# A change to a kernel

A Trainium2 kernel in raw Bass. Each change is traced through the code before it is run; then its result is given, and at the end why.

## The inputs

From the reference program:

~~~python
kernel_name = 'mk_flamingo_gated_d2_seqx_r8_0d108c'
~~~

The reference program's inputs, by name, type and shape:

~~~text
x: float32 [8, 128, 128]
ctx_512: float32 [8, 77, 64]
g_xattn: float32 [2]
g_ffn: float32 [2]
L0_xattn_Wq: float32 [128, 1024]
L0_xattn_Wk: float32 [64, 1024]
L0_xattn_Wv: float32 [64, 1024]
L0_xattn_Wo: float32 [1024, 128]
L0_xattn_bo: float32 [128]
L0_ffn_Wqkv: float32 [6, 128, 3072]
L0_ffn_q_scale: float32 [6, 64]
L0_ffn_k_scale: float32 [6, 64]
L0_ffn_Wo: float32 [6, 1024, 128]
L0_ffn_ln_g: float32 [6, 128]
L0_ffn_ln_b: float32 [6, 128]
L0_ffn_W1: float32 [6, 128, 682]
L0_ffn_b1: float32 [6, 682]
L0_ffn_W2: float32 [6, 341, 128]
L0_ffn_b2: float32 [6, 128]
L1_xattn_Wq: float32 [128, 128]
L1_xattn_bq: float32 [128]
L1_xattn_Wk: float32 [64, 128]
L1_xattn_bk: float32 [128]
L1_xattn_Wv: float32 [64, 128]
L1_xattn_bv: float32 [128]
L1_xattn_Wo: float32 [128, 128]
L1_xattn_bo: float32 [128]
L1_ffn_gate: float32 [128, 8]
L1_ffn_experts_w1: float32 [8, 128, 512]
L1_ffn_experts_w2: float32 [8, 512, 128]
L1_ffn_experts_w3: float32 [8, 128, 512]
~~~

## The kernel

This version passes the check below. Parts that the changes do not touch are left out, as marked.

~~~python
from contextlib import ExitStack
import numpy as np
import concourse.bass as bass
from concourse import mybir
F32 = mybir.dt.float32
F32R = mybir.dt.float32r
BF16 = mybir.dt.bfloat16
U32 = mybir.dt.uint32
ALU = mybir.AluOpType
ACT = mybir.ActivationFunctionType
AX = mybir.AxisListType
P = 128
B = 8
CTX = 77
CD = 64
H = 16
GH = 8
HD = 64
HC = 8
DEPTH = 6
F = 341
FC = (F + P - 1) // P
FR = F - (FC - 1) * P
E = 8
EH = 512
EC = EH // P
UNITS = 2 * B
# ... lines 28 to 30 left out
EPS = 1e-5
QKV = 3 * H * HD
CYCLES = UNITS * DEPTH // 4
A0 = 0
B0 = UNITS
C0 = UNITS * (1 + DEPTH)
def rotary_tables():
    half = np.arange(0, HD, 2, dtype=np.float32)
# ... lines 39 to 64 left out
def build(nc, t, out):
    ctx = ExitStack()
    with ctx:
        def sb(name, shape, dt=F32):
            return ctx.enter_context(nc.sbuf_tensor(name, shape, dt))
        def sem(name):
            return ctx.enter_context(nc.semaphore(name))
        ident = sb("ident", [P, P])
# ... lines 73 to 81 left out
        tgate = sb("tgate", [P, 4])
        bias_row = sb("bias_row", [P, 2, P])
        resid = sb("resid", [P, B, P])
        local = sb("local", [P, B, P])
        normed = sb("normed", [P, B, P])
        stats = sb("stats", [P, B, 6])
        moments = sb("moments", [P, B, 2])
        rstd = sb("rstd", [P, B])
# ... lines 90 to 101 left out
        xn_high, xn_low = (w[:, 4 * EH:6 * EH].rearrange("p (f n) -> p f n", f=2) for w in (w_high, w_low))
# ... lines 103 to 116 left out
        gate_w = sb("gate_w", [P, E])
# ... lines 118 to 120 left out
        x_parts = sb("x_parts", [P, 2, P], F32R)
# ... lines 122 to 124 left out
        safe_var = sb("safe_var", [P, B])
        minus_half = sb("minus_half", [P, 2 * GH])
# ... lines 127 to 133 left out
        ctx_stage = sb("ctx_stage", [P, 2, CTX])
        kc_t = sb("kc_t", [CD, 2, B * CTX])
        kc_heads = sb("kc_heads", [CD, 2, GH, CTX])
# ... lines 137 to 142 stand in the diff
        heads_out = sb("heads_out", [P, GH * HD])
        heads_t = sb("heads_t", [P, 4, P])
        pair_n = sb("pair_n", [P, 2, P])
# ... lines 146 to 153 left out
        silu = sb("silu", [P, 2, 4 * P])
# ... lines 155 to 162 left out
        ps = ctx.enter_context(nc.psum_tensor("ps", [P, 8, 512], F32))
        QK_BANK, S_BANK, T_BANK, V_BANK, O_BANK = 0, 2, 4, 6, 7
        LOADS = {"ident": 1, "const": 5, "x": 1, "ctx": 3, "wa": 4, "small": 4, "tab": 6, "wc": 8, "wqkv": 1, "wo_b": 1,
                 "ffn_in": 7, "ffn_out": 3, "up0": 2, "up1": 2, "down0": 1, "down1": 1}
        loaded = {n: sem("loaded_" + n) for n in LOADS}
        def landed(eng, name, times=1):
            eng.wait_ge(loaded[name], 16 * LOADS[name] * times)
        let_pass = sem("let_pass")
        def wait_alone(eng, semaphore, value):
            eng.wait_ge(semaphore, value)
            eng.sem_inc(let_pass, 1)
        const_ready = sem("const_ready")
        ones_ready = sem("ones_ready")
        tg_ready = sem("tg_ready")
        ln_var, sg_sb = sem("ln_var"), sem("sg_sb")
        prep_ps, prep_act, prep_dve = sem("prep_ps"), sem("prep_act"), sem("prep_dve")
        ln_stats, ln_mom, ln_rstd, ln_out = sem("ln_stats"), sem("ln_mom"), sem("ln_rstd"), sem("ln_out")
        resid_done = sem("resid_done")
        stage_ready = sem("stage_ready")
        stage_high = sem("stage_high")
        high_sb, low_sb, e_split = sem("high_sb"), sem("low_sb"), sem("e_split")
        xt_ps, xt_sb = sem("xt_ps"), sem("xt_sb")
        k_stage = sem("k_stage")
        qk_ps, v_ps, v_sb = sem("qk_ps"), sem("v_ps"), sem("v_sb")
        raw_sb, sq_sb, ss_sb, rn_sb, un_sb, rot_sb, ra_sb = (
            sem(n) for n in ("raw_sb", "sq_sb", "ss_sb", "rn_sb", "un_sb", "rot_sb", "ra_sb"))
        t_ps, t_sb = sem("t_ps"), sem("t_sb")
        s_ps, max_sb, sub_sb, p_sb = (sem(n) for n in ("s_ps", "max_sb", "sub_sb", "p_sb"))
        pt_ps, pt_sb, pv_ps, rs_sb, o_sb = (sem(n) for n in ("pt_ps", "pt_sb", "pv_ps", "rs_sb", "o_sb"))
        ot_ps, ot_sb, y_ps, y_sb = (sem(n) for n in ("ot_ps", "ot_sb", "y_ps", "y_sb"))
        sh_ps, sh_sb, fs_sb, fm_sb, fv_sb, fr_sb, fn_sb, fx_ps, fx_sb, fg_ps, fc_sb, fa_ps, fg_sb, fh_sb, fy_ps, fy_sb = (
# ... lines 194 to 199 stand in the diff
        table_back = sem("table_back")
        stored = sem("stored")
        def slots(eng, slot):
            def pair(b, lo, hi, nxt):
                for g in range(2):
                    slot(b, g, lambda d, g=g: lo <= g + d <= hi, nxt)
            pair(0, 0, 9, True)
            pair(1, -2, 9, True)
            with eng.Fori(2, B - 1) as b:
# ... lines 209 to 228 left out
        LN_C, LN_D = 2, 3
        block = ctx.enter_context(nc.Block())
        @block.sync
        def _(sp):
# ... lines 233 to 252 left out
            for k, name in enumerate(("L0_ffn_q_scale", "L0_ffn_k_scale")):
                rows = t[name].rearrange("l d -> (l d)").partition_broadcast(P).rearrange("p (l d) -> p l d", l=DEPTH)
                load(rot_tab[:, :, k, 0, :], rows, "tab")
                for a in range(2):
                    half = HD // 2
# ... lines 258 to 330 left out
            sp.wait_ge(ey_sb, 2 * E)
            sp.dma_start(out.rearrange("b s d -> s b d"), resid[:]).then_inc(stored, 16)
            sp.wait_ge(stored, 16)
        @block.tensor
        def _(pe):
            def prepare():
# ... lines 337 to 345 left out
                for b in range(B):
                    tr = pe.transpose(ps[:, 4 + b // 4, (b % 4) * CTX:(b % 4) * CTX + CTX],
                                      ctx_twice[:, b, :, :], ident[0:CTX, 0:CTX])
                tr.then_inc(prep_ps, 1)
                pe.wait_ge(prep_act, 2)
                for h in range(H):
                    r = slice(HD * (h % 2), HD * (h % 2) + HD)
                    pe.matmul(ps[:, 6 + h % 2, (h // 2) * CD:(h // 2) * CD + CD], wq_t[r, h // 2, :],
                              wkv_t[r, 0, h // 2, :], start=True, stop=True)
                for h in range(H):
                    r = slice(HD * (h % 2), HD * (h % 2) + HD)
                    mm = pe.matmul(ps[r, h // 8, (h // 2 % 4) * P:(h // 2 % 4) * P + P], wkv_t[r, 1, h // 2, :],
                                   wo_a[r, h // 2, :], start=True, stop=True)
                mm.then_inc(prep_ps, 1)
            def prepare_second():
                landed(pe, "wc")
                for g in range(2):
                    for k in range(2):
                        mm = pe.matmul(ps[0:CD, 2 + 2 * g + k, 0:4 * CTX], wkv_c[:, 0, g * CD:g * CD + CD],
                                       ctx_t[0:CD, 4 * k:4 * k + 4, :], start=True, stop=True)
                mm.then_inc(prep_ps, 1)
                for b in range(B):
                    mm = pe.matmul(ps[0:CTX, 6 + b // 4, (b % 4) * P:(b % 4) * P + P], ctx_t[0:CD, b, :],
                                   wkv_c[:, 1, :], start=True, stop=True)
                mm.then_inc(prep_ps, 1)
            def transpose_x(count, parts):
                pe.wait_ge(stage_ready, count)
                for k in range(parts):
                    src = x_stage[:] if parts == 1 else x_stages[:, k, :].bitcast(F32)
                    tr = pe.transpose(ps[:, T_BANK, k * P:k * P + P], src, ident[:])
# ... lines 376 to 393 left out
            def weigh_values(keys, width, value):
                for at in range(GH):
                    mm = pe.matmul(ps[:, V_BANK + at // 4, (at % 4) * width:(at % 4) * width + width],
                                   probs_t[0:keys, at, :], value(at), start=True, stop=True)
                mm.then_inc(pv_ps, 1)
            def cross_attention(kind, n0, b0):
                hd = HC if kind == "C" else HD
                def slot(b, g, has, nxt):
                    n = n0 + 2 * b + g
                    if has(0):
                        if g == 0:
                            pe.wait_ge(xt_sb, 2 * (b0 + b + 1))
                        if has(-2):
                            pe.wait_ge(t_sb, n - 1)
                        if has(-4):
                            pe.wait_ge(y_sb, n - 3)
                        if kind == "A":
                            for j in range(4):
                                h = g * GH + 2 * j
                                mm = pe.matmul(ps[:, QK_BANK + g, j * P:j * P + P], w_qk[:, h:h + 2, :], x_t[:],
                                               start=True, stop=True)
                        else:
                            mm = pe.matmul(ps[0:CD, QK_BANK + g, 0:P], wq_c[:, g * CD:g * CD + CD], x_t[:],
                                           start=True, stop=True)
                        mm.then_inc(t_ps, 1)
                    if has(-2):
                        pe.wait_ge(p_sb, n - 1)
                        if has(-3):
                            pe.wait_ge(pt_sb, n - 2)
                        transpose_probs(CTX)
                    if has(-3):
                        transpose_heads(n - 3, kind == "A")
                    if has(-1):
                        pe.wait_ge(t_sb, n)
                        pe.wait_ge(k_stage, n if kind == "A" else n - C0 + UNITS)
# ... lines 429 to 431 left out
                        for j in range(4):
                            for k in range(2):
                                r = slice(HD * k, HD * k + HD)
                                if kind == "A":
                                    mm = pe.matmul(ps[:, S_BANK + k, j * CTX:(j + 1) * CTX], qk_t[r, j, :],
                                                   ctx_stage[r, gs, :], start=True, stop=True)
                        if kind == "C":
                            for k in range(2):
                                mm = pe.matmul(ps[:, S_BANK + k, 0:4 * CTX], qk_t[0:CD, 0, :],
                                               kc_heads[:, gs, 4 * k:4 * k + 4, :], start=True, stop=True)
                        mm.then_inc(s_ps, 1)
                    if has(-3):
# ... lines 444 to 446 left out
                        if kind == "C":
                            mm = pe.matmul(o, heads_t[0:CD, 0, :], wo_c[:, gy, :], start=True, stop=True)
                        else:
                            for j in range(4):
                                mm = pe.matmul(o, heads_t[:, j, :], w_vo[:, 4 * gy + j, :], start=(j == 0), stop=(j == 3))
                        mm.then_inc(y_ps, 1)
# ... lines 453 to 468 left out
            def local_layers():
                def slot(c, s, has, ff, nxt, more):
# ... lines 471 to 530 left out
                    if has(-1):
# ... lines 532 to 539 left out
                        elif ff(-2):
                            done, each = ((fx_sb, 1), (fc_sb, 2), (fh_sb, FC))[s - 1]
# ... lines 542 to 544 left out
                        for j in range(4):
                            for k in range(2):
                                r = slice(HD * k, HD * k + HD)
                                mm = pe.matmul(ps[:, S_BANK + k, j * P:(j + 1) * P], qk_t[r, j, :], qk_t[r, 4 + j, :],
# ... lines 549 to 564 left out
                def feed_forward(c, s, ff):
                    if s == 0 and ff(-3):
# ... lines 567 to 569 left out
                        for b in range(2):
                            o = ps[:, S_BANK + 1, b * P:b * P + P]
                            for k in range(FC):
                                w = P if k < FC - 1 else FR + 1
                                mm = pe.matmul(o, pair_hid[0:w, k, b * P:b * P + P], w2_b[0:w, k, :],
                                               start=(k == 0), stop=(k == FC - 1))
                        mm.then_inc(fy_ps, 1)
# ... lines 577 to 579 left out
                    if s == 0:
                        pe.wait_ge(y_sb, B0 + 4 * (c - 1))
                        for b in range(2):
                            mm = pe.matmul(ps[:, S_BANK, b * CD:b * CD + CD], down[:],
                                           local[:, bass.ds(b_in + b, 1), CD:P], start=True, stop=True)
                        mm.then_inc(sh_ps, 1)
# ... lines 586 to 590 left out
                    if s >= 2:
                        off, ready = ((F, fg_ps), (0, fa_ps))[s - 2]
# ... lines 593 to 596 left out
                        for k in range(FC):
                            w = P if k < FC - 1 else FR
                            mm = pe.matmul(ps[0:w, S_BANK + k // 2, (k % 2) * 2 * P:(k % 2 + 1) * 2 * P],
                                           w1_b[:, off + k * P:off + k * P + w], pair_t[:], start=True, stop=True)
                        mm.then_inc(ready, 1)
# ... lines 602 to 622 stand in the diff
                            pe.wait_ge(eg_sb, q - 1)
                            pe.wait_ge(eh_sb, q - 1)
                        for j, done in enumerate((eg_ps, eu_ps)):
                            product(ps[:, 2 * j + c % 2, :], up_high[:, k, j, c * P:c * P + P],
                                    up_low[:, k, j, c * P:c * P + P], xn_high[:, hf, :], xn_low[:, hf, :])\
                                .then_inc(done, 1)
                def down_proj(e, k, hf, first):
                    s = 2 * e + hf
                    if hf == 0:
                        pe.wait_ge(loaded[f"down{k}"], (e - k) * 8 + 16)
                    pe.wait_ge(eh_sb, (s + 1) * EC)
                    if not first:
                        pe.wait_ge(ey_sb, s - 1)
                    for b in range(4):
                        for c in range(EC):
                            mm = pe.matmul(ps[:, 4 + hf, b * P:b * P + P], hidden[:, hf, c, b * P:b * P + P],
                                           w_down[:, k, c, :], start=(c == 0), stop=(c == EC - 1))
                    mm.then_inc(ey_ps, 1)
                def expert_pair(e, first, last):
                    for k in range(2):
                        for hf in range(2):
                            s = 2 * k + hf
                            if not (last and s == 3):
# ... lines 646 to 652 stand in the diff
                expert_pair(E - 2, False, True)
            prepare()
            pe.wait_ge(prep_act, 4)
            pe.wait_ge(prep_dve, 1)
            cross_attention("A", A0, 0)
            prepare_second()
            pe.wait_ge(prep_act, 6)
            pe.wait_ge(prep_dve, 3)
            pe.wait_ge(const_ready, 5)
            local_layers()
            cross_attention("C", C0, B + B * DEPTH)
            experts()
        @block.scalar
        def _(act):
            def prepare():
                landed(act, "small")
                act.activation(tgate[:], gates[:], ACT.Tanh).then_inc(tg_ready, 1)
# ... lines 670 to 680 left out
            def prepare_second():
                act.wait_ge(prep_ps, 3)
                landed(act, "wc")
                for g in range(2):
                    act.activation(kc_t[:, g, :].rearrange("p (a c) -> p a c", a=2),
                                   ps[0:CD, 2 + 2 * g:4 + 2 * g, 0:4 * CTX], ACT.Identity,
                                   bias=bqk_c[:, 1, g:g + 1]).then_inc(prep_act, 1)
            def upper_weights(l, g):
                act.wait_ge(loaded["wqkv"], 16 * l + 16)
                act.activation(weight_groups(w_high)[:, g], weight_groups(raw)[:, g], ACT.Copy).then_inc(high_sb, 1)
            def copy_x(count, shift):
# ... lines 692 to 694 left out
                dst = x_parts[:] if shift else x_t[:].unsqueeze(1)
# ... lines 696 to 717 left out
            def cross_attention(kind, n0, b0):
                def slot(b, g, has, nxt):
                    n = n0 + 2 * b + g
                    if has(-1):
                        act.wait_ge(t_ps, n)
                        if has(-2):
                            act.wait_ge(s_ps, n - 1)
                        gq = (g - 1) % 2
                        if kind == "A":
                            act.activation(qk_t[:, 0:4, :].rearrange("p c n -> p (c n)"), ps[:, QK_BANK + gq, :],
                                           ACT.Copy).then_inc(t_sb, 1)
                        else:
                            act.activation(qk_t[0:CD, 0, :], ps[0:CD, QK_BANK + gq, 0:P], ACT.Identity,
                                           bias=bq_scaled[:, gq:gq + 1], scale=HC ** -0.5).then_inc(t_sb, 1)
                    if has(-2):
                        exponent(n - 2, has, CTX)
                    if has(-3):
                        copy_heads(n - 3, has, kind == "A")
                    if has(-2):
                        copy_probs(n - 2, has, CTX)
                    if g == 1 and nxt:
                        copy_x(b0 + b + 2, 0)
                    if kind == "A" and isinstance(b, int) and b == B - 1:
                        upper_weights(0, g)
                copy_x(b0 + 1, 0)
                slots(act, slot)
            def local_layers():
                def slot(c, s, has, ff, nxt, more):
# ... lines 746 to 769 left out
                    if has(-1):
# ... lines 771 to 773 left out
                        act.activation(qk_t[:].rearrange("p (a c) n -> p a (c n)", a=2),
                                       ps[:, QK_BANK:QK_BANK + 2, :], ACT.Copy).then_inc(t_sb, 1)
# ... lines 776 to 782 left out
                    if s == 2 and ff(-2):
# ... lines 784 to 788 left out
                        if ff(-3):
                            act.wait_ge(table_back, c - 2)
                        act.activation(table_call[:], tgate[:, 0:1], ACT.Exp).then_inc(table_back, 1)
# ... lines 792 to 810 stand in the diff
            local_layers()
            cross_attention("C", C0, B + B * DEPTH)
# ... lines 813 to 826 stand in the diff
                    if kind == "A":
                        pool.tensor_copy(ctx_stage[:, g, :], ctx_t[:, bass.ds(b, 1), :].rearrange("p a c -> p (a c)"))\
                            .then_inc(k_stage, 1)
                    else:
                        src = kc_t[:, g, bass.ds(b * CTX, CTX)].unsqueeze(1).to_broadcast([CD, GH, CTX])
                        pool.tensor_tensor(kc_heads[:, g, :, :], src,
                                           head_of[:].unsqueeze(2).to_broadcast([CD, GH, CTX]), ALU.mult)\
                            .then_inc(k_stage, 1)
                slots(pool, slot)
            def local_units():
                def slot(c, s, has, ff, nxt, more):
                    m = 4 * c + s
                    half = HD // 2
# ... lines 840 to 843 left out
                    if has(0):
# ... lines 845 to 847 left out
                        pool.tensor_tensor(rot_cos[:], raw_qk[:], table(0, 0, HD), ALU.mult).then_inc(rot_sb, 1)
                        for a in range(2):
                            other = half * (1 - a)
                            pool.tensor_tensor(rot_sin[:, :, :, half * a:half * a + half],
                                               raw_qk[:, :, :, other:other + half], table(1, half * a, half),
                                               ALU.mult).then_inc(rot_sb, 1)
                    if s == 0 and ff(-2):
                        wait_alone(pool, fm_sb, 2 * (c - 1))
                        pool.tensor_scalar(pair_var[:], pair_mom[:, :, 1], EPS, None, ALU.add).then_inc(fv_sb, 1)
                        wait_alone(pool, fv_sb, c - 1)
                        pool.tensor_tensor(pair_rstd[:], pair_var[:], minus_half[:, 0:2], ALU.pow).then_inc(fr_sb, 1)
                    if has(0):
                        wait_alone(pool, ss_sb, m + 1)
                        if has(-1):
                            wait_alone(pool, un_sb, m)
# ... lines 863 to 868 stand in the diff
            pool.memset(vc_ones[:, :, :, HC:HC + 1], 1.0).then_inc(ones_ready, 1)
# ... lines 870 to 896 stand in the diff
                dve.tensor_copy(high, whole).then_inc(done, 1)
                dve.wait_ge(done, before + 1)
                dve.tensor_tensor(low, whole, high.bitcast(F32), ALU.subtract).then_inc(done, 1)
            def lower_weights(l, g):
                high, low, whole = (weight_groups(w)[:, g] for w in (w_high, w_low, raw))
                dve.wait_ge(high_sb, 2 * l + g + 1)
                dve.tensor_tensor(low, whole, high.bitcast(F32), ALU.subtract).then_inc(low_sb, 1)
# ... lines 904 to 918 left out
            def divide_heads(n, has, hd):
                if hd == HD:
                    heads = [ps[:, V_BANK:V_BANK + 2, 0:4 * (hd + 1)].rearrange("p a (h d) -> p a h d", h=4)]
                else:
                    row = GH * (hd + 1)
                    heads = []
                    for a in range(2):
                        first = 4 * a * (hd + 1)
# ... lines 927 to 945 left out
            def subtract_max(n, has, keys):
# ... lines 947 to 951 left out
                if has(-3):
                    dve.wait_ge(p_sb, n)
# ... lines 954 to 960 stand in the diff
                    if has(-3):
                        divide_heads(n - 3, has, hd)
                    if g == 1 and nxt:
                        stage(src, b + 1, b0 + b + 1)
                    if has(-1):
                        subtract_max(n - 1, lambda d: has(d + 1), CTX)
                    if has(-3):
                        dve.wait_ge(y_ps, n - 2)
                        if has(-4):
                            dve.wait_ge(y_sb, n - 3)
                        k = 0 if kind == "A" else 1
                        x = resid[:, bass.ds(b + (g - 3) // 2, 1), :]
                        dve.scalar_tensor_tensor(x, ps[:, QK_BANK + 1 - g, 0:P].rearrange("p (a d) -> p a d", a=1),
# ... lines 974 to 984 stand in the diff
                    b_now, _ = in_layer(c)
                    b_last, _ = in_layer(c - 1) if has(-4) else (0, 0)
                    if has(-3):
                        divide_heads(n - 3, has, HD)
                    if has(-1):
                        dve.wait_ge(rn_sb, m)
                        dve.wait_ge(ra_sb, m)
                        dve.tensor_tensor(turned[:], turned[:], rnorm[:].rearrange("p (a h) -> p a h", a=2)
                                          .unsqueeze(3).to_broadcast([P, 2, GH, HD]), ALU.mult).then_inc(un_sb, 1)
# ... lines 994 to 998 left out
                    if has(0):
# ... lines 1000 to 1002 left out
                        dve.tensor_reduce(sumsq[:], squares[:], AX.X, ALU.add).then_inc(ss_sb, 1)
                    if has(-3):
                        dve.wait_ge(y_ps, n - 2)
                        if has(-4):
                            dve.wait_ge(y_sb, n - 3)
                        x = local[:, bass.ds(b_now if s == 3 else b_last + (s + 1) // 2, 1), :]
                        dve.tensor_tensor(x, ps[:, V_BANK, 0:P].rearrange("p (a d) -> p a d", a=1), x, ALU.add)\
                           .then_inc(y_sb, 1)
                    if s == 1 and nxt:
                        stage_parts(b_now + 1, B + 2 * c + 1)
                    if s == 3 and nxt:
                        if ff(-3):
                            dve.wait_ge(fy_sb, c - 2)
                        stage_parts(in_layer(c + 1)[0], B + 2 * c + 2)
                    if has(0):
# ... lines 1018 to 1020 left out
                        dve.tensor_tensor(turned[:], rot_cos[:], rot_sin[:], ALU.add).then_inc(ra_sb, 1)
                    if has(-1):
                        subtract_max(n - 1, lambda d: has(d + 1), P)
                    if s == 0 and ff(-2):
                        dve.wait_ge(fr_sb, c - 1)
# ... lines 1026 to 1031 stand in the diff
                        x = local[:, bass.ds(in_layer(c - 3)[0], 2), :]
                        dve.tensor_tensor(x, ps[:, S_BANK + 1, 0:2 * P].rearrange("p (b d) -> p b d", b=2), x, ALU.add)\
                           .then_inc(fy_sb, 1)
# ... lines 1035 to 1037 left out
                    if s == 0:
                        x = local[:, bass.ds(b_in, 2), 0:CD]
                        dve.wait_ge(y_sb, B0 + 4 * (c - 1))
# ... lines 1041 to 1050 left out
                    if s == 1:
                        dve.wait_ge(loaded["ffn_in"], (l_in + 1) * (16 * LOADS["ffn_in"]))
                        dve.wait_ge(fx_ps, c - 1)
                        dve.tensor_scalar(pair_t[:], ps[:, S_BANK, 0:2 * P], ln_b[:, 0:1], ln_b[:, 1:2],
                                          ALU.mult, ALU.add).then_inc(fx_sb, 1)
# ... lines 1056 to 1062 left out
                    if s == 3:
                        dve.wait_ge(fa_ps, c - 1)
                        dve.wait_ge(fg_sb, FC * (c - 1))
                        for k in range(FC):
                            w = P if k < FC - 1 else FR
                            dve.scalar_tensor_tensor(pair_hid[0:w, k, :],
                                                     ps[0:w, S_BANK + k // 2, (k % 2) * 2 * P:(k % 2 + 1) * 2 * P],
# ... lines 1070 to 1080 stand in the diff
                    done[0] += 1
                    ins.then_inc(rt_own, 1)
                    return done[0]
                dve.wait_ge(lg_ps, 1)
                n = own(dve.tensor_copy(logits[:].rearrange("p b e -> p (b e)"), ps[:, 7, 0:B * E]))
                dve.wait_ge(rt_own, n)
                for b in range(B):
                    ins = dve.max(top[:, b, :], logits[:, b, :])
                n = own(ins)
                dve.wait_ge(rt_own, n)
                for b in range(B):
                    ins = dve.max_index(top_at[:, b, :], top[:, b, :], logits[:, b, :])
                n = own(ins)
                dve.wait_ge(rt_own, n)
                n = own(dve.tensor_tensor(pair_w[:, 0, :], top[:, :, 1], top[:, :, 0], ALU.subtract))
                n = own(dve.tensor_copy(top_atf[:], top_at[:]))
                dve.wait_ge(rt_act, 1)
                n = own(dve.tensor_scalar(pair_w[:, 2, :], pair_w[:, 1, :], 1.0, None, ALU.add))
                dve.wait_ge(rt_own, n)
                n = own(dve.reciprocal(pair_w[:, 2, :], pair_w[:, 2, :]))
                dve.wait_ge(rt_own, n)
                n = own(dve.tensor_scalar(pair_w[:, 2, :], pair_w[:, 2, :], tgate[:, 3:4], None, ALU.mult))
                dve.wait_ge(rt_own, n)
                n = own(dve.tensor_tensor(pair_w[:, 3, :], pair_w[:, 2, :], pair_w[:, 1, :], ALU.mult))
                dve.wait_ge(rt_own, n)
                for k in range(2):
                    for b in range(B):
                        ins = dve.tensor_scalar(tok_w[:, k, b, :], iota[:], top_atf[:, b, k:k + 1],
                                                pair_w[:, 2 + k, b:b + 1], ALU.is_equal, ALU.mult)
                n = own(ins)
# ... lines 1111 to 1123 stand in the diff
                        dve.tensor_tensor(hidden[:, hf, c, :], ps[:, 2 + c % 2, :], silu[:, c % 2, :], ALU.mult)\
                           .then_inc(eh_sb, 1)
                def weigh(e, k, hf, first):
                    s = 2 * e + hf
                    if hf == 0:
                        dve.tensor_copy(tok_we[:, k, :], tok_w[:, 2, :, bass.ds(e, 1)].rearrange("p b e -> p (b e)"))\
                           .then_inc(tokwe_sb, 1)
                        dve.wait_ge(tokwe_sb, e + 1)
                    dve.wait_ge(ey_ps, s + 1)
                    if not first:
                        dve.wait_ge(ey_sb, s - 1)
                    for b in range(4):
                        x = resid[:, 4 * hf + b, :]
                        ins = dve.scalar_tensor_tensor(x, ps[:, 4 + hf, b * P:b * P + P],
                                                       tok_we[:, k, 4 * hf + b:4 * hf + b + 1], x, ALU.mult, ALU.add)
                    ins.then_inc(ey_sb, 1)
                def expert_pair(e, first, last):
                    for k in range(2):
                        for hf in range(2):
                            s = 2 * k + hf
                            if not (last and s == 3):
                                multiply(e + (s + 1) // 2, (s + 1) % 2)
# ... lines 1146 to 1152 stand in the diff
                expert_pair(E - 2, False, True)
            def prepare_second():
                landed(dve, "wc")
                dve.tensor_scalar(bq_scaled[:], bqk_c[:, 0, :], HC ** -0.5, None, ALU.mult).then_inc(prep_dve, 1)
                dve.wait_ge(prep_ps, 4)
                dve.wait_ge(ones_ready, 4)
                dve.tensor_tensor(vc_ones[:, :, :, 0:HC].rearrange("p (a b) h d -> p a b h d", a=1)[:, 0],
# ... lines 1160 to 1166 stand in the diff
            dve.tensor_copy(mask16[:], mask_row[:].unsqueeze(1).to_broadcast([P, 4, P])).then_inc(const_ready, 1)
            dve.memset(pair_hid[:, FC - 1, :], 1.0).then_inc(const_ready, 1)
            landed(dve, "tab")
            dve.tensor_tensor(rot_tab[:].rearrange("p l a b d -> p l (a b d)"),
                              rot_tab[:].rearrange("p l a b d -> p l (a b d)"),
                              rot_base[:].rearrange("p a b d -> p (a b d)").unsqueeze(1)
                              .to_broadcast([P, DEPTH, 4 * HD]), ALU.mult).then_inc(const_ready, 1)
            dve.wait_ge(prep_ps, 1)
            dve.tensor_copy(ctx_t[:].rearrange("p (a b) c -> p a (b c)", a=2), ps[:, 4:6, 0:4 * CTX])\
# ... lines 1176 to 1198 stand in the diff
        "L0_ffn_W1", "L0_ffn_b1", "L0_ffn_W2", "L0_ffn_b2",
        "L1_xattn_Wq", "L1_xattn_bq", "L1_xattn_Wk", "L1_xattn_bk", "L1_xattn_Wv", "L1_xattn_bv",
        "L1_xattn_Wo", "L1_xattn_bo",
# ... lines 1202 to 1214 left out
~~~

## The check

Each version is built for the chip and then run in the instruction-level simulator with its race detector on. The run must end, and the outputs must be finite and agree with the reference within bounds. A version can fail by a data race, a semaphore race, a deadlock, NaN or inf, wrong values, a read of memory that it has not written, or a refusal by the build. The simulator fills memory that was never written with NaN and refuses most reads of bytes that still belong to an earlier tile. The race detector takes semaphore waits and drains, with what follows from them, as order. Queue order serves between TensorE's matmuls and transposes, except in the row-tile case below; on another engine it does not order a compute instruction's write after an earlier compute instruction's read, whatever the distance. It also counts as data races, when nothing orders them, two engines on one PSUM bank and 32-partition quadrant, reads included; two matmuls from different row tiles of one tiling mode into one bank and quadrant; and two Pool instructions in which different Q7 cores both read or both write the same 16 partitions, the cores being counted from each operand's start partition. A wait on an engine's compute instruction covers its earlier compute instructions. Most reads of SBUF or PSUM bytes last written under another tensor's name are refused, padding included.

## Change 1, to the kernel above

~~~diff
--- before.py
+++ after.py
@@ -137,6 +137,7 @@
         vc_ones = sb("vc_ones", [CTX, B, H, HC + 1])
         row_max = sb("row_max", [P, GH])
         shifted = sb("shifted", [P, GH, P])
+        x_router = shifted
         probs = sb("probs", [P, GH, P])
         probs_t = sb("probs_t", [P, GH, P])
         rsum = sb("rsum", [P, GH])
@@ -194,6 +195,7 @@
             sem(n) for n in ("sh_ps", "sh_sb", "fs_sb", "fm_sb", "fv_sb", "fr_sb", "fn_sb", "fx_ps", "fx_sb",
                              "fg_ps", "fc_sb", "fa_ps", "fg_sb", "fh_sb", "fy_ps", "fy_sb"))
         ex_ps, ex_sb = sem("ex_ps"), sem("ex_sb")
+        xr_sb = sem("xr_sb")
         lg_ps, rt_own, rt_act, tokwe_sb = (sem(n) for n in ("lg_ps", "rt_own", "rt_act", "tokwe_sb"))
         eg_ps, eu_ps, eg_sb, eh_sb, ey_ps, ey_sb = (
             sem(n) for n in ("eg_ps", "eu_ps", "eg_sb", "eh_sb", "ey_ps", "ey_sb"))
@@ -602,21 +604,23 @@
                 transpose_x(B + 1, 2)
                 local_slots(pe, slot)
             def experts():
-                for hf in range(2):
-                    pe.wait_ge(ln_out, B * LN_D + 4 * hf + 4)
+                def transpose_half(hf):
+                    pe.wait_ge(ln_out, 4 * (2 * LN_D + hf + 1))
                     for b in range(4):
                         tr = pe.transpose(ps[:, 6 + hf, b * P:b * P + P], normed[:, 4 * hf + b, :], ident[:])
                     tr.then_inc(ex_ps, 1)
-                pe.wait_ge(ex_sb, 4)
-                for b in range(B):
-                    for k, part in enumerate((xn_high, xn_low)):
-                        mm = pe.matmul(ps[:, 7, b * E:b * E + E],
-                                       part[:, b // 4, (b % 4) * P:(b % 4) * P + P].bitcast(F32),
-                                       gate_w[:], start=(k == 0), stop=(k == 1))
-                mm.then_inc(lg_ps, 1)
+                def router_logits():
+                    pe.wait_ge(xr_sb, 2)
+                    pe.wait_ge(ex_sb, 4)
+                    for b in range(B):
+                        mm = pe.matmul(ps[:, 7, b * E:b * E + E], x_router[:, b, :], gate_w[:],
+                                       start=True, stop=True)
+                    mm.then_inc(lg_ps, 1)
                 def up(e, k, hf, first):
                     if hf == 0:
                         pe.wait_ge(e_split, 2 * e + 2)
+                    if first:
+                        pe.wait_ge(ex_sb, 2)
                     for c in range(EC):
                         q = (2 * e + hf) * EC + c
                         if not (first and c < 2):
@@ -646,7 +650,10 @@
                                 ne = e + (s + 1) // 2
                                 up(ne, ((s + 1) // 2) % 2, (s + 1) % 2, False)
                             down_proj(e + k, k, hf, first and s < 2)
+                transpose_half(0)
                 up(0, 0, 0, True)
+                transpose_half(1)
+                router_logits()
                 expert_pair(0, True, False)
                 with pe.Fori(1, E // 2 - 1) as j:
                     expert_pair(2 * j, False, False)
@@ -792,19 +799,27 @@
                 copy_x(B + 1, 1)
                 local_slots(act, slot)
             def experts():
+                def copy_half(hf):
+                    act.wait_ge(ex_ps, hf + 1)
+                    act.activation(x_router[:, 4 * hf:4 * hf + 4, :].rearrange("p b n -> p (b n)"),
+                                   ps[:, 6 + hf, :], ACT.Copy).then_inc(xr_sb, 1)
+                def gates_of(s0, first):
+                    for c in range(EC):
+                        q = s0 * EC + c
+                        act.wait_ge(eg_ps, q + 1)
+                        if not (first and c < 2):
+                            act.wait_ge(eh_sb, q - 1)
+                        act.activation(silu[:, c % 2, :], ps[:, c % 2, :], ACT.Silu).then_inc(eg_sb, 1)
+                copy_half(0)
+                gates_of(0, True)
+                copy_half(1)
                 act.wait_ge(rt_own, 4)
                 act.activation(pair_w[:, 1, :], pair_w[:, 0, :], ACT.Exp).then_inc(rt_act, 1)
-                def pair(e, first):
+                for s in range(1, 4):
+                    gates_of(s, False)
+                with act.Fori(1, E // 2) as j:
                     for s in range(4):
-                        for c in range(EC):
-                            q = (2 * e + s) * EC + c
-                            act.wait_ge(eg_ps, q + 1)
-                            if not (first and s == 0 and c < 2):
-                                act.wait_ge(eh_sb, q - 1)
-                            act.activation(silu[:, c % 2, :], ps[:, c % 2, :], ACT.Silu).then_inc(eg_sb, 1)
-                pair(0, True)
-                with act.Fori(1, E // 2) as j:
-                    pair(2 * j, False)
+                        gates_of(4 * j + s, False)
             prepare()
             cross_attention("A", A0, 0)
             prepare_second()
@@ -813,14 +828,17 @@
             experts()
         @block.gpsimd
         def _(pool):
-            def norm_scale(k):
-                wait_alone(pool, ln_mom, B * (k + 1))
-                pool.tensor_scalar(safe_var[:], moments[:, :, 1], EPS, None, ALU.add).then_inc(ln_var, 1)
-                wait_alone(pool, ln_var, k + 1)
-                pool.tensor_tensor(rstd[:], safe_var[:], minus_half[:, 0:B], ALU.pow).then_inc(ln_rstd, 1)
-            def stage_keys(kind, n0, k0):
+            def norm_scale(i):
+                half = slice(4 * (i % 2), 4 * (i % 2) + 4)
+                wait_alone(pool, ln_mom, 4 * (i + 1))
+                pool.tensor_scalar(safe_var[:, half], moments[:, half, 1], EPS, None, ALU.add).then_inc(ln_var, 1)
+                wait_alone(pool, ln_var, i + 1)
+                pool.tensor_tensor(rstd[:, half], safe_var[:, half], minus_half[:, 0:4], ALU.pow).then_inc(ln_rstd, 1)
+            def stage_keys(kind, n0, k0, after):
                 def slot(b, g, has, nxt):
                     if not has(0):
+                        if isinstance(b, int) and b == B and g == 0:
+                            norm_scale(2 * after)
                         return
                     if has(-2):
                         wait_alone(pool, s_ps, n0 + 2 * b + g - 1)
@@ -863,6 +881,8 @@
                         pool.tensor_scalar(safe_sq[:], sumsq[:], 1e-24, None, ALU.max).then_inc(sg_sb, 1)
                         wait_alone(pool, sg_sb, m + 1)
                         pool.tensor_tensor(rnorm[:], safe_sq[:], minus_half[:], ALU.pow).then_inc(rn_sb, 1)
+                    if isinstance(c, int) and c == CYCLES + 1 and s == 1:
+                        norm_scale(2 * LN_C)
                 local_slots(pool, slot)
             pool.memset(v_ones[:, :, :, :, HD:HD + 1], 1.0).then_inc(ones_ready, 1)
             pool.memset(ctx_ones[:, :, CD:CD + 1], 1.0).then_inc(ones_ready, 1)
@@ -870,27 +890,28 @@
             pool.memset(minus_half[:], -0.5).then_inc(ones_ready, 1)
             pool.wait_ge(ones_ready, 4)
             norm_scale(0)
+            norm_scale(1)
             pool.wait_ge(prep_dve, 1)
-            stage_keys("A", A0, 0)
-            norm_scale(1)
+            stage_keys("A", A0, 0, 1)
+            norm_scale(3)
             pool.wait_ge(const_ready, 5)
             local_units()
-            norm_scale(LN_C)
-            stage_keys("C", C0, UNITS)
-            norm_scale(LN_D)
+            norm_scale(2 * LN_C + 1)
+            stage_keys("C", C0, UNITS, LN_D)
+            norm_scale(2 * LN_D + 1)
         @block.vector
         def _(dve):
-            def layer_norm(k, src, dst, ready, meanwhile=lambda: None):
-                ready()
-                for b in range(B):
+            def measure(i, src):
+                ready = 4 * (i + 1)
+                for b in range(4 * (i % 2), 4 * (i % 2) + 4):
                     dve.bn_stats(stats[:, b, :], src[:, b, :]).then_inc(ln_stats, 1)
-                wait_alone(dve, ln_stats, B * (k + 1))
-                for b in range(B):
+                wait_alone(dve, ln_stats, ready)
+                for b in range(4 * (i % 2), 4 * (i % 2) + 4):
                     dve.bn_aggr(moments[:, b, :], stats[:, b, :]).then_inc(ln_mom, 1)
-                meanwhile()
-                dve.wait_ge(ln_mom, B * (k + 1))
-                dve.wait_ge(ln_rstd, k + 1)
-                for b in range(B):
+            def normalise(i, src, dst):
+                dve.wait_ge(ln_mom, 4 * (i + 1))
+                dve.wait_ge(ln_rstd, i + 1)
+                for b in range(4 * (i % 2), 4 * (i % 2) + 4):
                     dve.tensor_scalar(dst[:, b, :], src[:, b, :], moments[:, b, 0:1], rstd[:, b:b + 1],
                                       ALU.subtract, ALU.mult).then_inc(ln_out, 1)
             def split(high, low, whole, done, before):
@@ -954,7 +975,20 @@
                 dve.tensor_tensor(shifted[:, :, 0:keys].rearrange("p (a h) k -> p a h k", a=2), scores,
                                   row_max[:].rearrange("p (a h) -> p a h", a=2).unsqueeze(3)
                                   .to_broadcast([P, 2, 4, keys]), ALU.subtract).then_inc(sub_sb, 1)
-            def cross_attention(kind, n0, b0, src):
+            def half_of(x, i):
+                return x[:, 4 * (i % 2):4 * (i % 2) + 4, :]
+            def add_bias(i):
+                k, done = (0, i - 1) if i < 2 * LN_C else (1, i - 1)
+                dve.scalar_tensor_tensor(half_of(resid, i), bias_row[:, k, :].unsqueeze(1).to_broadcast([P, 4, P]),
+                                         tgate[:, k:k + 1], half_of(resid, i), ALU.mult, ALU.add)\
+                   .then_inc(resid_done, 1)
+                dve.wait_ge(resid_done, done)
+            def add_local(i):
+                dve.scalar_tensor_tensor(half_of(resid, i), half_of(local, i), tgate[:, 2:3], half_of(resid, i),
+                                         ALU.mult, ALU.add).then_inc(resid_done, 1)
+                dve.wait_ge(resid_done, i - 1)
+            def cross_attention(kind, n0, b0, src, after, second):
+                after_dst = local if kind == "A" else normed
                 hd = HC if kind == "C" else HD
                 def slot(b, g, has, nxt):
                     n = n0 + 2 * b + g
@@ -974,11 +1008,17 @@
                                                  tgate[:, k:k + 1], x, ALU.mult, ALU.add).then_inc(y_sb, 1)
                     if kind == "A" and isinstance(b, int) and b == B:
                         lower_weights(0, g)
+                    if isinstance(b, int) and b == B and g == 0:
+                        dve.wait_ge(y_sb, n0 + UNITS // 2)
+                        add_bias(2 * after)
+                        measure(2 * after, resid)
+                        normalise(2 * after, resid, after_dst)
                 stage(src, 0, b0)
                 if kind == "C":
                     split_expert(0, 0)
+                second()
                 slots(dve, slot)
-            def local_layers():
+            def local_layers(second):
                 def slot(c, s, has, ff, nxt, more):
                     n = B0 + 4 * c + s
                     m = 4 * c + s
@@ -1026,6 +1066,12 @@
                         for b in range(2):
                             dve.tensor_scalar(pair_n[:, b, :], pair_n[:, b, :], pair_mom[:, b, 0:1],
                                               pair_rstd[:, b:b + 1], ALU.subtract, ALU.mult).then_inc(fn_sb, 1)
+                    if isinstance(c, int) and c == CYCLES + 1 and s == 1:
+                        dve.wait_ge(fy_sb, CYCLES - 2)
+                        add_local(2 * LN_C)
+                        measure(2 * LN_C, resid)
+                    if isinstance(c, int) and c == CYCLES + 1 and s == 2:
+                        normalise(2 * LN_C, resid, normed)
                 def feed_forward(c, s, ff):
                     if s == 0 and ff(-3):
                         dve.wait_ge(fy_ps, c - 2)
@@ -1070,11 +1116,8 @@
                                                      b1_b[0:w, 0, k:k + 1], gelu[0:w, k, :], ALU.add, ALU.mult)\
                                .then_inc(fh_sb, 1)
                 stage_parts(0, B)
+                second()
                 local_slots(dve, slot)
-            def add_bias(k, done):
-                dve.scalar_tensor_tensor(resid[:], bias_row[:, k, :].unsqueeze(1).to_broadcast([P, B, P]),
-                                         tgate[:, k:k + 1], resid[:], ALU.mult, ALU.add).then_inc(resid_done, 1)
-                dve.wait_ge(resid_done, done)
             def route():
                 done = [0]
                 def own(ins):
@@ -1111,13 +1154,12 @@
                 dve.wait_ge(rt_own, n)
                 n = own(dve.tensor_tensor(tok_w[:, 2, :, :], tok_w[:, 0, :, :], tok_w[:, 1, :, :], ALU.add))
                 dve.wait_ge(rt_own, n)
-            def experts():
-                for hf in range(2):
+            def experts(second_begin, second_end):
+                def two_parts(hf):
                     dve.wait_ge(ex_ps, hf + 1)
                     split(xn_high[:, hf, :], xn_low[:, hf, :], ps[:, 6 + hf, :], ex_sb, 2 * hf)
-                route()
-                def multiply(e, hf):
-                    for c in range(EC):
+                def multiply(e, hf, chunks=range(EC)):
+                    for c in chunks:
                         q = (2 * e + hf) * EC + c
                         dve.wait_ge(eu_ps, q + 1)
                         dve.wait_ge(eg_sb, q + 1)
@@ -1146,7 +1188,13 @@
                             if hf == 0 and not (last and k == 1):
                                 split_expert(e + k + 1, 1 - k)
                             weigh(e + k, k, hf, first and s < 2)
-                multiply(0, 0)
+                two_parts(0)
+                second_begin()
+                multiply(0, 0, range(2))
+                second_end()
+                multiply(0, 0, range(2, EC))
+                two_parts(1)
+                route()
                 expert_pair(0, True, False)
                 with dve.Fori(1, E // 2 - 1) as j:
                     expert_pair(2 * j, False, False)
@@ -1160,7 +1208,11 @@
                                   ps[0:CTX, 6:8, :].rearrange("p a (b h d) -> p (a b) h d", b=4, h=H),
                                   bv_c[:].rearrange("p (h d) -> p h d", h=H).unsqueeze(1).to_broadcast([CTX, B, H, HC]),
                                   ALU.add).then_inc(prep_dve, 1)
-            layer_norm(0, resid, normed, lambda: landed(dve, "x"))
+            landed(dve, "x")
+            for i in range(2):
+                measure(i, resid)
+            for i in range(2):
+                normalise(i, resid, normed)
             landed(dve, "const")
             landed(dve, "ident")
             dve.tensor_copy(ident16[:], ident[:]).then_inc(const_ready, 1)
@@ -1176,23 +1228,31 @@
                .then_inc(prep_dve, 1)
             dve.wait_ge(tg_ready, 1)
             dve.wait_ge(ln_out, B)
-            cross_attention("A", A0, 0, normed)
-            dve.wait_ge(y_sb, UNITS)
-            dve.tensor_scalar(x_parts[CD:P, :, 0:1], ident[CD:P, 0:2].unsqueeze(2), 0.0, None, ALU.mult).then_inc(const_ready, 1)
-            add_bias(0, 1)
-            layer_norm(1, resid, local, lambda: None, prepare_second)
-            dve.wait_ge(ln_out, 2 * B)
-            local_layers()
-            dve.wait_ge(fy_sb, CYCLES)
-            dve.scalar_tensor_tensor(resid[:], local[:], tgate[:, 2:3], resid[:], ALU.mult, ALU.add)\
-               .then_inc(resid_done, 1)
-            layer_norm(LN_C, resid, normed, lambda: dve.wait_ge(resid_done, 2))
-            dve.wait_ge(ln_out, B * (LN_C + 1))
-            cross_attention("C", C0, B + B * DEPTH, normed)
-            dve.wait_ge(y_sb, C0 + UNITS)
-            add_bias(1, 3)
-            layer_norm(LN_D, resid, normed, lambda: None)
-            experts()
+            cross_attention("A", A0, 0, normed, 1, lambda: None)
+            dve.tensor_scalar(x_parts[CD:P, :, 0:1], ident[CD:P, 0:2].unsqueeze(2), 0.0, None, ALU.mult)\
+               .then_inc(const_ready, 1)
+            def second_local():
+                dve.wait_ge(y_sb, UNITS)
+                add_bias(3)
+                measure(3, resid)
+                prepare_second()
+                normalise(3, resid, local)
+                dve.wait_ge(ln_out, 4 * 4)
+            dve.wait_ge(ln_out, 4 * 3)
+            local_layers(second_local)
+            def second_cross():
+                dve.wait_ge(fy_sb, CYCLES)
+                add_local(2 * LN_C + 1)
+                measure(2 * LN_C + 1, resid)
+                normalise(2 * LN_C + 1, resid, normed)
+                dve.wait_ge(ln_out, 4 * (2 * LN_C + 2))
+            dve.wait_ge(ln_out, 4 * (2 * LN_C + 1))
+            cross_attention("C", C0, B + B * DEPTH, normed, LN_D, second_cross)
+            def second_begin():
+                dve.wait_ge(y_sb, C0 + UNITS)
+                add_bias(2 * LN_D + 1)
+                measure(2 * LN_D + 1, resid)
+            experts(second_begin, lambda: normalise(2 * LN_D + 1, resid, normed))
 _INS = ["x", "ctx_512", "g_xattn", "g_ffn",
         "L0_xattn_Wq", "L0_xattn_Wk", "L0_xattn_Wv", "L0_xattn_Wo", "L0_xattn_bo",
         "L0_ffn_Wqkv", "L0_ffn_q_scale", "L0_ffn_k_scale", "L0_ffn_Wo", "L0_ffn_ln_g", "L0_ffn_ln_b",
~~~

### Trace

1. The diff, in order.
   - `x_router = shifted`: an alias of an SBUF tensor [P, 8, P]. New semaphore `xr_sb`.
   - PE `experts`: transposes by half into banks 6 and 7. Logits come from `x_router` by one fp32 product into bank 7. `up(0,0,0)` moves between the two halves, with a wait `ex_sb >= 2`.
   - ACT `experts`: `copy_half` reads banks 6 and 7 into `x_router`; the gates are unrolled by `gates_of`.
   - Pool: `norm_scale(i)` works per half and is called inside the last slots.
   - DVE: `layer_norm` becomes `measure` and `normalise` per half. `add_bias` and `add_local` work per half, on `resid_done`. `prepare_second` moves into `second_local`.
   - DVE `experts`: `two_parts(0)`, second-half norm around `multiply(0, 0, ...)`, then `two_parts(1)`, `route`.

2. Half-norm counts. `measure(i)` brings `ln_mom` to 4(i+1). Pool waits 4(i+1), and `ln_var` and `ln_rstd` reach i+1. `normalise` waits `ln_rstd >= i+1` and brings `ln_out` to 4(i+1). Pool calls i in the order 0, 1, 2, 3, 4, 5, 6, 7: the slot call `norm_scale(2 * after)` gives 2 and 6, `norm_scale(2 * LN_C)` gives 4. DVE uses the same order. The last PE waits are 4·(6+0+1) = 28 and 32, which match i = 6 and 7.

3. `resid_done` has one writer, DVE. i = 2, 3 wait 1, 2; `add_local(4)` and `add_local(5)` wait 3, 4; i = 6, 7 wait 5, 6. All are met by the instruction just issued, so `measure` follows a landed `resid` half. `k` is 0 for i < 4 and 1 after. The counts agree.

4. Is `resid` half 0 complete in the slot b = 8, g = 0? The line is `dve.wait_ge(y_sb, n0 + UNITS // 2)`, eight units, which are batches 0 to 3. The add at that slot is unit 16 - 3 = 13, so the wait is already nearly past. For the local tail, c = 49, s = 1 waits `fy_sb >= 46`. In the last layer cycles 44 and 45 hold batches 0 to 3, and the add for cycle c - 3 = 46 was issued at s = 0. Both close.

5. Could Pool and DVE block each other there? DVE at b = 8, g = 0 issues `measure`, then waits `ln_rstd`. Pool at b = 8, g = 0 takes `if not has(0)` and waits `ln_mom`, which `measure` supplies without Pool. At c = 49, Pool's call needs `measure(4)`, issued by DVE at s = 1, and DVE waits only at s = 2. No cycle shows.

6. `prepare_second` on DVE now follows `stage_parts(0, B)`. PE reaches its own `prepare_second` after its cross attention, with no need of DVE's local slots, and then waits `prep_dve >= 3`. DVE issues that add in `second()` before `local_slots`. No deadlock.

7. `x_router` bytes. The previous users of `shifted` are DVE `subtract_max` (writes) and ACT `exponent` (reads). PE waits `p_sb` before it transposes the probabilities, finishes cross attention, then issues the transposes that increment `ex_ps`. ACT waits `ex_ps >= hf + 1` before it writes. The last read and write are thus behind the new write. PE reads after `pe.wait_ge(xr_sb, 2)`, both halves written under the same tensor. Shape [P, 4·128] against one 512-word bank matches, and fp32 by fp32 operands are legal.

8. `up(0,0,0)` writes banks 0 to 3 earlier than before. Could DVE still read the last y from bank 0 or 1? PE first meets `pe.wait_ge(ex_sb, 2)`. That is the low part from `two_parts(0)`, which DVE issues after all of cross attention, and a wait on it covers earlier DVE instructions. Chunks 2 and 3 need `eh_sb >= 1` and 2, which `multiply(0, 0, range(2))` gives before `second_end`. ACT reaches `gates_of(0, True)` after only `ex_ps >= 1`. So the interleaving moves forward: PE then waits `ln_out >= 32` from `second_end`, DVE `two_parts(1)` waits `ex_ps >= 2`, and `route` waits `lg_ps`.

9. Banks 6 and 7 as read. In the old code only DVE read the expert transposes, through `split(...)`. Now there are two readers:
   - ACT: `act.wait_ge(ex_ps, hf + 1)` then an activation from `ps[:, 6 + hf, :]`.
   - DVE: `dve.wait_ge(ex_ps, hf + 1)` then `split(xn_high[:, hf, :], xn_low[:, hf, :], ps[:, 6 + hf, :], ex_sb, 2 * hf)`, which reads the bank in `tensor_copy(high, whole)` and again in the subtraction.
   
   Does anything order the two? For hf = 0, both wait for `ex_ps >= 1`, incremented once by the fourth transpose. ACT's copy increments `xr_sb`, which only PE waits for, in `router_logits`. DVE's split increments `ex_sb`, which only PE waits for, in `up` and `router_logits`. ACT has no wait on `ex_sb`, and DVE has none on `xr_sb`.

10. Does an indirect path help? For hf = 0, ACT's copy comes first in its `experts`. DVE's first later wait on ACT is `eg_sb` in `multiply`, after the split. On the other side, ACT waits `eg_ps` only after its copy. Hence ACT's read of bank 6 and DVE's two reads of bank 6, all 128 partitions, are unordered on every schedule.

11. For hf = 1, ACT has passed `gates_of(0, True)` with waits on `eh_sb` up to 2, all before `two_parts(1)`. DVE has waited `eg_sb >= 4` in chunk 3, which ACT increments before `copy_half(1)`. Neither orders the bank 7 reads. The same conflict repeats there.

12. Is a read against a read a fault? The check counts two engines on one PSUM bank and quadrant, reads included. The Trainium skill's page "PSUM — Partial Sum Buffer" says that ScalarE read with VectorE read on one bank and quadrant raises `PSUM_COLLISION`, and that colliding readers mostly get wrong data. Disjoint banks would be safe, but here the bank is the same one.

13. Remaining places. Router logits into bank 7 wait `xr_sb >= 2` and `ex_sb >= 4`, so both readers have finished. `up(0,0,1)` follows that wait, so half 1 of `xn_high` and `xn_low` is written. `rt_act` still follows `rt_own >= 4`. The left-out lines of `slots` and `local_slots` cannot insert a wait between the two reads in `experts`, whose bodies are printed.

14. Weighing. Counts, hang paths and the alias close. The bank 6 conflict between `copy_half(0)` and `two_parts(0)` is certain, released by the same semaphore value; bank 7 repeats it. The forecast is a data race reported on the PSUM bank.

Verdict before the run: it fails with a data race (chance of passing: 4 in 100).

### Result

The version failed with a data race.

~~~text
PsumBankConflict: PSUM bank conflict (core 0): Activation READ(ps) and the earlier DVE READ(ps) both use PSUM bank 6, partitions 0-31, and nothing orders them: the earlier instruction is DVE instruction #1544 and engine Activation is only synchronized with DVE instructions through #1542.
Prior Instruction I-8655 : DVE TensorCopy wait:S[ex_ps]>=1 out=[dt.float32r@w_high_set+2048:[[3072, 128], [1, 512]]] in=[dt.float32@ps_set+3072:[[4096, 128], [1, 512]]]  update:S[ex_sb]++1
Current Instruction I-5977 : ACT Activation wait:S[ex_ps]>=1 out=[dt.float32@shifted_set:[[1024, 128], [1, 512]]] in=[dt.float32@ps_set+3072:[[4096, 128], [1, 512]], 0, 1, 0] func=ActivationFunctionType.Copy  update:S[xr_sb]++1
~~~

## Trying a fix

Steps 9 and 10 of the trace found this fault: DVE instruction #1544 is the `tensor_copy` of `two_parts(0)`, the Activation READ is `copy_half(0)`, both on bank 6 behind `ex_ps` >= 1. ACT must follow both DVE reads of each half, so it needs `ex_sb` >= 2 * hf + 2; that also mends bank 7.

~~~diff
--- before.py
+++ after.py
@@ -802,4 +802,5 @@
                 def copy_half(hf):
                     act.wait_ge(ex_ps, hf + 1)
+                    act.wait_ge(ex_sb, 2 * hf + 2)
                     act.activation(x_router[:, 4 * hf:4 * hf + 4, :].rearrange("p b n -> p (b n)"),
                                    ps[:, 6 + hf, :], ACT.Copy).then_inc(xr_sb, 1)
~~~

The counts 2 and 4 are reached by the subtraction of each split, after both DVE reads of the bank. DVE needs nothing from `copy_half(0)` before `two_parts(0)`, and `gates_of(0, True)` stands ahead of `copy_half(1)`, so no cycle forms. The third `ex_sb` increment follows `eg_sb` >= 4, hence ACT's first wait. Bank 7 logits still wait for both readers. The remaining risk is a second fault later in `experts`, which the stopped run hid. Chance of passing: 88 in 100.

The patched version passed the check.

The run confirms that the patched version passes the check; it was not run on a chip. The patch cures the fault: each ACT copy now follows DVE's two reads of its bank. It gives up the overlap of copy and split and keeps the rest of the change. The one line serves both halves, and its count for bank 7 was not tried alone. The `ex_ps` wait kept beside it is redundant, because `two_parts` already waits for it.

## Why change 1 failed

The deciding rule is that two engines may not be in one PSUM bank and quadrant at once, two readers included; a shared wait on the producer orders neither reader against the other. The check states the rule, and the Trainium skill's PSUM page measured it on trn2. Before the change DVE alone read these transposes, so its split had no rival. On a chip the data would be at risk whenever the two reads overlap, which a shared release makes likely (not run).

The trace in hindsight. Steps 9 and 10 decided it, and their conclusion holds.

Step 4 is false at "c = 49, s = 1 waits `fy_sb >= 46`". `CYCLES = UNITS * DEPTH // 4` is 16·6 // 4 = 24, so c is 25 and the wait is 22. Its "cycles 44 and 45" are 20 and 21, and its "c - 3 = 46" is 22. The closing still holds, since the add for cycle 22 brings `fy_sb` to 23.

Step 5 is false at "At c = 49", which is again 25.

Step 9 is false at "`ex_sb`, which only PE waits for": `split` itself runs `dve.wait_ge(done, before + 1)` on it. That is DVE waiting for DVE, so the two readers stay unordered.

Step 7 leaned on the left-out body of `exponent`. The bank 7 repeat in step 11 was not reported; the patched version orders it by the same line, with `ex_sb` >= 4.

To carry over. When a change adds a second engine as reader of a PSUM bank, look for a wait, or a chain of waits, that puts one reader after the other. A shared wait on the producer is no such order, and ScalarE and VectorE reads of one bank and quadrant collide when they overlap in time, as any other accesses of two engines there do.
